# A change to a kernel

A Trainium2 kernel in raw Bass. Each change is traced through the code before it is run; then its result is given, and at the end why.

## The inputs

From the reference program:

~~~python
kernel_name = 'mk_xattn_ffn_d2_seqx_r4_0e161b'
~~~

The reference program's inputs, by name, type and shape:

~~~text
x: float32 [16, 128, 256]
ctx_1024: float32 [16, 128, 256]
mask_Bx1x1xS2_ik0: int32 [16, 1, 1, 128]
L0_xattn_Wq: float32 [256, 256]
L0_xattn_bq: float32 [256]
L0_xattn_Wk: float32 [256, 256]
L0_xattn_bk: float32 [256]
L0_xattn_Wv: float32 [256, 256]
L0_xattn_bv: float32 [256]
L0_xattn_gamma: float32 [256]
L0_xattn_beta: float32 [256]
L0_ffn_Wr: float32 [8, 256]
L0_ffn_br: float32 [8]
L0_ffn_Wl1: float32 [8, 256, 1024]
L0_ffn_bl1: float32 [8, 1024]
L0_ffn_Wl2: float32 [8, 512, 256]
L0_ffn_bl2: float32 [8, 256]
L0_ffn_biases_N: float32 [8]
L1_xattn_Wq: float32 [256, 1024]
L1_xattn_Wk: float32 [256, 1024]
L1_xattn_Wv: float32 [256, 1024]
L1_xattn_Wk_ip: float32 [256, 1024]
L1_xattn_Wv_ip: float32 [256, 1024]
L1_xattn_Wk_ap: float32 [256, 1024]
L1_xattn_Wv_ap: float32 [256, 1024]
L1_xattn_Wo: float32 [1024, 256]
L1_xattn_bo: float32 [256]
L1_xattn_rel_k: float32 [33, 64]
L1_xattn_rel_v: float32 [33, 64]
L1_xattn_alpha: float32 []
L1_xattn_beta: float32 []
L1_ffn_w1: float32 [1024, 256]
L1_ffn_conv_w: float32 [1024, 1, 3]
L1_ffn_conv_b: float32 [1024]
L1_ffn_w2: float32 [256, 1024]
~~~

## The kernel

This version passes the check below. Parts that the changes do not touch are left out, as marked.

~~~python
from contextlib import ExitStack
import itertools
import numpy as np
import concourse.bass as bass
from concourse import mybir
F32 = mybir.dt.float32
BF16 = mybir.dt.bfloat16
I32 = mybir.dt.int32
U32 = mybir.dt.uint32
ALU = mybir.AluOpType
ACT = mybir.ActivationFunctionType
X = mybir.AxisListType.X
P = 128
# ... lines 14 to 88 left out
def layer0(nc, t, shared):
    with ExitStack() as ctx:
        early, used = shared["early"], [0]
        def sb(name, shape, dt=F32):
            n = int(np.prod(shape[1:]))
            if dt != F32 or used[0] + n > early.shape[1]:
                return ctx.enter_context(nc.sbuf_tensor(name, shape, dt))
            a = early[:, used[0]:used[0] + n]
            used[0] += n
            if len(shape) == 3:
                a = a.rearrange("p (a b) -> p a b", a=shape[1])
            if len(shape) == 4:
                a = a.rearrange("p (a b c) -> p a b c", a=shape[1], b=shape[2])
            return a
# ... lines 103 to 111 left out
        ident, before, ones = cst("ident"), cst("before"), cst("ones")
# ... lines 113 to 178 left out
        S = [ps(f"a_S{j}", [P, MT0, P]) for j in range(HPT)]
# ... lines 180 to 297 left out
        def _(pool):
            nc.gpsimd.memset(zeros[:, :], 0.0).then_inc(s_setup, 1)
            nc.gpsimd.memset(shared["mhalf"][:, :], -0.5).then_inc(s_setup, 1)
# ... lines 301 to 305 left out
            def inverse_std(link, eps, ready, done, b, k):
# ... lines 307 to 309 left out
                nc.gpsimd.tensor_tensor(rstd[:, k, 1:2], rstd[:, k, 0:1], shared["mhalf"][:, :], ALU.pow).then_inc(done, 1)
# ... lines 311 to 354 left out
        def _(act):
# ... lines 356 to 378 left out
            def exps(b, p, h):
                act.wait_ge(g["s_max"], 2 * b + h + 1)
                since(act, g["p_mm"], 4 * (b - 1))
                for u in range(HPT // 2):
                    j = h * (HPT // 2) + u
                    for m in range(MT0):
                        ins = nc.scalar.activation(soft[p][h][:, u, m, :], S[j][:, m, :], ACT.Exp, bias=top[:, j, m:m + 1])
# ... lines 386 to 398 left out
            def exp_scores(b):
                act.wait_ge(g["score"], b + 1)
                nc.scalar.activation(escore[:, bass.ds(b, 1), :].rearrange("p o e -> p (o e)"), score[:, :], ACT.Exp,
# ... lines 402 to 735 left out
                    rows = rows_scaled(b - 2)
                if lists:
                    best = choose_best(best)
                if behind:
                    rows_out(b - 2, i - 1, p, rows)
                if lists:
                    best = choose_index(best)
                if behind:
                    rows_stats(b - 2, p)
                if lists:
                    choose(b - 3, choose_hot(b - 3, best))
                if behind:
                    rows_normal(b - 2, i - 1, p)
                if lists:
                    row = list_rows(b - 3, list_counts(b - 3))
                    list_slots(b - 3, i - 2 + p, 1 - p, list_sums(b - 3, row))
            by_batch(steps)(dve)
            dve.wait_ge(g["slot"], NB)
            dve.wait_ge(g["prefix"], NB)
            fin(nc.vector.tensor_tensor(count[:, :], base[:, :], cst("list"), ALU.subtract))
            nc.vector.tensor_copy(count_i[:, :], count[:, :]).then_inc(s_count, 1)
            fin(nc.vector.tensor_tensor(cmp16[:, :, :], count[:, :].unsqueeze(2).to_broadcast([P, NE, NB]),
                                        cst("sizes").unsqueeze(1).to_broadcast([P, NE, NB]), ALU.is_gt))
            fin(nc.vector.tensor_reduce(ntile[:, :], cmp16[:, :, :], X, ALU.add))
            fin(nc.vector.tensor_tensor(cmp8[:, :, :], cst("upto").rearrange("p (a b) -> p a b", a=NE),
                                        ntile[:, :].unsqueeze(1).to_broadcast([P, NE, NE]), ALU.mult))
            fin(nc.vector.tensor_reduce(tile_end[:, :], cmp8[:, :, :], X, ALU.add))
            fin(nc.vector.tensor_tensor(tile_start[:, :], tile_end[:, :], ntile[:, :], ALU.subtract))
            fin(nc.vector.scalar_tensor_tensor(shift[:, :], tile_start[:, :], -float(P), cst("list"), ALU.mult, ALU.add))
            fin(nc.vector.tensor_scalar(last[:, :], tile_end[:, NE - 1:NE], -1.0, None, ALU.add))
            fin(nc.vector.tensor_scalar(tt[:, :], cst("tiles"), last[:, 0:1], None, ALU.min))
            fin(nc.vector.tensor_tensor(cmpt[:, :, :], tile_end[:, :].unsqueeze(1).to_broadcast([P, N_TILES, NE]),
                                        tt[:, :].unsqueeze(2).to_broadcast([P, N_TILES, NE]), ALU.is_le))
            fin(nc.vector.tensor_reduce(te[:, :], cmpt[:, :, :], X, ALU.add))
            nc.vector.tensor_copy(shared["tile_expert"][:, :], te[:, :])
            fin(nc.vector.tensor_tensor(cmpt[:, :, :], cst("expert").unsqueeze(1).to_broadcast([P, N_TILES, NE]),
                                        te[:, :].unsqueeze(2).to_broadcast([P, N_TILES, NE]), ALU.is_equal))
            fin(nc.vector.tensor_tensor(cmpt[:, :, :], cmpt[:, :, :], shift[:, :].unsqueeze(1).to_broadcast([P, N_TILES, NE]), ALU.mult))
            fin(nc.vector.tensor_reduce(tr[:, :], cmpt[:, :, :], X, ALU.add))
            fin(nc.vector.scalar_tensor_tensor(tr[:, :], tt[:, :], float(P), tr[:, :], ALU.mult, ALU.add))
            nc.vector.tensor_copy(shared["tile_row"][:, :], tr[:, :])
            fin.end()
            for n in range(EARLY_HALVES - 4, EARLY_HALVES - 2):
                k, _, rows, bank = text_part(n)
                dve.wait_ge(text_mm, n + 1)
                dve.wait_ge(shared["s_text_out"][k], 16 * (n // TEXT_BANKS))
                nc.vector.tensor_copy(rows, bank).then_inc(text_dv, 1)
def experts(nc, t, shared):
    with ExitStack() as ctx:
        def sb(name, shape, dt=F32):
            return ctx.enter_context(nc.sbuf_tensor(name, shape, dt))
        def ps(name, shape, dt=F32):
            return ctx.enter_context(nc.psum_tensor(name, shape, dt))
        def sem(name):
            shared["semaphores"].append(nc.alloc_semaphore(name=name))
            return shared["semaphores"][-1]
        a, z = CONST_AT["ident"]
        ident = shared["const"][:, a:z]
        w1, w2, b1, b2 = (shared[n] for n in ("w1", "w2", "b1", "b2"))
        tile_expert, tile_row = shared["tile_expert"], shared["tile_row"]
        rows = [sb(f"b_rows{p}", [P, D]) for p in range(2)]
        rowsT = [sb(f"b_rowsT{p}", [P, KD, P]) for p in range(2)]
        gate = [sb(f"b_gate{p}", [P, KH, P]) for p in range(2)]
        hidT = [sb(f"b_hidT{p}", [P, KH, P]) for p in range(2)]
        bias = [sb(f"b_bias{p}", [P, 2 * KH]) for p in range(2)]
        own = [[sb(f"b_w{p}{h}", [P, KD, HE]) for h in range(2)] for p in range(2)]
        out = [sb(f"b_out{p}", [P, D]) for p in range(2)]
        zeros = sb("b_zeros", [P, BANDW])
        n = NB * TOPK
        chances, shifts = (sb(f"b_{a}", [P, n, NE])[:, :, :] for a in ("chances", "shifts"))
        val, moved = (sb(f"b_{a}", [P, NB, TOPK])[:, :, :] for a in ("val", "moved"))
        tot = sb("b_tot", [P, NB])[:, :]
        G = [ps(f"b_G{p}", [P, KH, P]) for p in range(2)]
        U = [ps(f"b_U{p}", [P, KH, P]) for p in range(2)]
        RT = ps("b_RT", [P, KD, P])
        Y = ps("b_Y", [P, D])
        s_b2 = sem("b_bias")
        s_zero = sem("b_zero")
        l_combine = sem("bl_combine")
        s_clear = sem("b_clear")
        s_in = [sem(f"b_in{p}") for p in range(2)]
        s_out = [sem(f"b_out_{p}") for p in range(2)]
        names = "rt_mm rt_sb g_mm u_mm bias_sb w_gate w_up silu hid y_mm y_sb"
        g = {n: sem("b_" + n) for n in names.split()}
        LOOP_FIRST, LOOP_TILES = 2, N_TILES - 3 - 4
        assert LOOP_TILES == 2 * LAYER1_PARTS == 2 * NH
        def by_tile(steps):
            def run(eng):
                for n in range(4):
                    steps(n, n // 2, n % 2)
                with eng.Fori(LOOP_FIRST, LOOP_FIRST + LOOP_TILES // 2) as i:
                    for p in range(2):
                        steps(i * 2 + p, i, p)
                for n in range(2 * LOOP_FIRST + LOOP_TILES, N_TILES):
                    steps(n, n // 2, n % 2)
            return run
        def there(n):
            return not isinstance(n, int) or 0 <= n < N_TILES
        block = ctx.enter_context(nc.Block())
        @block.sync
        def _(sp):
            def load(n, p):
                at = tile_row[0:1, n:n + 1] if isinstance(n, int) else tile_row[0:1, bass.ds(n, 1)]
                row = sp.value_load(at, min_val=0, max_val=NE * ROWS_E - P)
                since(sp, g["rt_mm"], n - 1)
                sp.dma_start(rows[p][:, :], t["lists"][bass.ds(row, P)]).then_inc(s_in[p], 16)
            def store(n, p):
                sp.wait_ge(g["y_sb"], n + 1)
                sp.dma_start(t["expert_out"][bass.ds(n * P, P)], out[p][:, :]).then_inc(s_out[p], 16)
            def steps(n, i, p):
                load(n, p)
                if there(n - 3):
                    store(n - 3, 1 - p)
                if not isinstance(n, int):
                    if p == 0:
                        shared["load_layer1"](sp, i - LOOP_FIRST)
                    else:
                        clear(sp, i - LOOP_FIRST)
            def clear(eng, h):
                eng.wait_ge(s_zero, 1)
                for d in t["prob_rows"]:
                    eng.dma_start(d[:, bass.ds(h, 1), :].rearrange("p o n -> p (o n)"), zeros[:, :]).then_inc(s_clear, 16)
            by_tile(steps)(sp)
            for n in range(N_TILES - 3, N_TILES):
                store(n, n % 2)
            sp.wait_ge(s_out[0], 16 * ((N_TILES + 1) // 2))
            sp.wait_ge(s_out[1], 16 * (N_TILES // 2))
            sp.wait_ge(s_clear, 16 * NH * len(t["prob_rows"]))
        @block.gpsimd
        def _(pool):
            for out in shared["s_text_out"]:
                pool.wait_ge(out, 16 * EARLY_HALVES // TEXT_BANKS)
            nc.gpsimd.memset(zeros[:, :], 0.0).then_inc(s_zero, 1)
        @block.scalar
        def _(act):
            def rows_sb(n, i, p):
                act.wait_ge(g["rt_mm"], n + 1)
                since(act, g["u_mm"], n - 1)
                nc.scalar.activation(rowsT[p][:, :, :], RT[:, :, :], ACT.Copy).then_inc(g["rt_sb"], 1)
            def activate(n, p):
                since(act, g["hid"], n - 1)
                act.wait_ge(g["bias_sb"], n + 1)
                apart(act, g["g_mm"], n + 1)
# ... lines 879 to 884 stand in the diff
            rows_sb(1, 0, 1)
            def steps(n, i, p):
                if there(n + 2):
                    rows_sb(n + 2, i + 1, p)
                if there(n + 1):
                    activate(n + 1, 1 - p)
                if isinstance(n, int) and n == 3:
                    at = 0
                    for s, m in SHORT:
                        act.dma_start(shared["short"][:, at:at + KD * NB * m], t[f"short_ctxT{s}"]).then_inc(shared["s_short"], 16)
                        at += KD * NB * m
            by_tile(steps)(act)
        def expert_of(eng, n):
            at = tile_expert[0:1, n:n + 1] if isinstance(n, int) else tile_expert[0:1, bass.ds(n, 1)]
            return eng.value_load(at, min_val=0, max_val=NE - 1)
        @block.tensor
        def _(pe):
            pe.wait_ge(shared["s_experts"], shared["experts_ready"])
            def transposes(n, i, p):
                pe.wait_ge(s_in[p], 16 * (i + 1))
                since(pe, g["rt_sb"], n)
                for c in range(KD):
                    ins = nc.tensor.transpose(RT[:, c, :], rows[p][:, c * P:(c + 1) * P], ident)
                ins.then_inc(g["rt_mm"], 1)
            def first_products(n, p, dst, h, weights, free, done):
                pe.wait_ge(weights, n + 1)
                pe.wait_ge(g["rt_sb"], n + 1)
                since(pe, free, n - 1)
                for m in range(KH):
                    for c in range(KD):
                        ins = nc.tensor.matmul(dst[p][:, m, :], own[p][h][:, c, m * P:(m + 1) * P], rowsT[p][:, c, :],
                                               start=(c == 0), stop=(c == KD - 1))
                ins.then_inc(done, 1)
            def gates(n, p):
                first_products(n, p, G, 0, g["w_gate"], g["silu"], g["g_mm"])
            def ups(n, p):
                first_products(n, p, U, 1, g["w_up"], g["hid"], g["u_mm"])
            transposes(0, 0, 0)
            gates(0, 0)
            transposes(1, 0, 1)
            ups(0, 0)
            def steps(n, i, p):
                if there(n + 1):
                    gates(n + 1, 1 - p)
                if there(n + 2):
                    transposes(n + 2, i + 1, p)
                if there(n + 1):
                    ups(n + 1, 1 - p)
                e = expert_of(pe, n)
                pe.wait_ge(g["hid"], n + 1)
                since(pe, g["y_sb"], n)
                for k in range(KH):
                    w = w2[:, bass.ds(e, 1), k, :].rearrange("p o n -> p (o n)")
                    ins = nc.tensor.matmul(Y[:, :], hidT[p][:, k, :], w, start=(k == 0), stop=(k == KH - 1))
                ins.then_inc(g["y_mm"], 1)
            by_tile(steps)(pe)
        @block.vector
        def _(dve):
            dve.wait_ge(shared["s_experts"], shared["experts_ready"])
            def combine():
                lk = Link(dve, l_combine, 8)
                lk.begin(0)
                onehot, weights = shared["onehot"], shared["weights"]
                flat = onehot[:, :, :, :].rearrange("p b k e -> p (b k) e")
                lk.add(nc.vector.tensor_tensor(chances.rearrange("p (b k) e -> p b k e", b=NB), onehot[:, :, :, :],
# ... lines 950 to 1067 left out
class Front:
    def __init__(self, nc, t, shared, sb):
# ... lines 1070 to 1072 left out
        self.nc, self.t, self.mhalf = nc, t, shared["mhalf"]
# ... lines 1074 to 1090 left out
    def inverse_std(self, pool, b):
        nc, rstd, agg, lk = self.nc, self.rstd, self.agg, Link(pool, self.l_pool, 2)
        since(pool, self.g["xn"], b)
        apart(pool, self.g["var"], b + 1)
        lk.begin(b)
        lk(nc.gpsimd.tensor_scalar(rstd[:, 0:1], agg[:, 1:2], EPS, None, ALU.add))
        lk(nc.gpsimd.tensor_tensor(rstd[:, 1:2], rstd[:, 0:1], self.mhalf[:, :], ALU.pow))
        nc.gpsimd.tensor_scalar(rstd[:, 2:3], agg[:, 0:1], rstd[:, 1:2], -1.0, ALU.mult, ALU.mult).then_inc(self.g["rstd"], 1)
    def whole_rows(self, pool, b, p):
        apart(pool, self.g["rnd"], b + 1)
        self.nc.gpsimd.tensor_scalar(self.xi[p][:, :], self.rnd[:, :], -ROUND, LEVELS, ALU.add, ALU.min).then_inc(self.g["xi"], 1)
    def normal(self, act, b, p):
        act.wait_ge(self.g["rstd"], b + 1)
        since(act, self.g["rnd"], b)
        self.nc.scalar.activation(self.xn[:, :], self.x_in[p][:, :], ACT.Identity, bias=self.rstd[:, 2:3], scale=self.rstd[:, 1:2])\
            .then_inc(self.g["xn"], 1)
    def rounded(self, act, b):
        act.wait_ge(self.g["inv1"], b + 1)
        since(act, self.g["xi"], b)
        self.nc.scalar.activation(self.rnd[:, :], self.xn[:, :], ACT.Identity, bias=self.round_up[:, 0:1], scale=self.inv1[:, 0:1])\
            .then_inc(self.g["rnd"], 1)
    def statistics(self, dve, b, i, p):
        lk = Link(dve, self.l_norm, 1)
        lk.begin(b)
        since(dve, self.g["var"], b)
        dve.wait_ge(self.s_in[p], 16 * (i + 1))
        done = lk.add(self.nc.vector.bn_stats(self.stat[:, :], self.x_in[p][:, :]))
        since(dve, self.g["rstd"], b)
        lk.wait(done)
        self.nc.vector.bn_aggr(self.agg[:, :], self.stat[:, :]).then_inc(self.g["var"], 1)
    def units(self, dve, b, p):
        nc, lk = self.nc, Link(dve, self.l_in, 2)
        lk.begin(b)
        dve.wait_ge(self.g["xn"], b + 1)
        lk(nc.vector.tensor_reduce(self.peak1[:, :], self.xn[:, :], X, ALU.max, apply_absolute_value=True))
        since(dve, self.g["row1_mm"], b - 1)
        lk(nc.vector.tensor_scalar(self.unit1[p][:, :], self.peak1[:, :], FLOOR, 1.0 / LEVELS, ALU.max, ALU.mult))
        since(dve, self.g["rnd"], b)
        nc.vector.reciprocal(self.inv1[:, :], self.unit1[p][:, :]).then_inc(self.g["inv1"], 1)
def attention1(nc, t, shared):
    with ExitStack() as ctx:
        def sb(name, shape, dt=F32):
            return ctx.enter_context(nc.sbuf_tensor(name, shape, dt))
        def ps(name, shape, dt=F32):
            return ctx.enter_context(nc.psum_tensor(name, shape, dt))
        def sem(name):
            shared["semaphores"].append(nc.alloc_semaphore(name=name))
            return shared["semaphores"][-1]
        const = shared["const"]
        def cst(name):
            a, z = CONST_AT[name]
            return const[:, a:z]
        ident = cst("ident")
        feed = shared["front"]
        weights = dict(shared["layer1"])
        weights["Wv2"] = sb("c_wv2", [P, KD, INNER])[:, :, :]
        weights["Wo"] = shared["b2"]
        assert NE == MT1
        wq, wo = weights["Wq"], weights["Wo"]
        wk, wv = ([weights[f"W{n}{s}"] for s in range(NS)] for n in "kv")
        relT = {n: sb(f"c_rel{n}T", [P, NREL]) for n in "kv"}
        relk = sb("c_steps_k", [P, 2 * NSTEP])
        steps_v = sb("c_steps_v", [P, DH1])
        first_row = sb("c_first_row", [P, DH1])
        first_v = sb("c_first_v", [P, P])
        bo = sb("c_bo", [P, D])
        alphas = sb("c_alphas", [P, 2])
        taps = sb("c_taps", [P, MH, 3])
        tanhs = sb("c_tanhs", [P, 2])
        coef = sb("c_coef", [P, NS, NH])
        wsum = sb("c_wsum", [P, 2])
        wscale = sb("c_wscale", [P, 2])
        two = range(2)
        wf, wunit = [weights[f"Wk{s}"].rearrange("p k n -> p (k n)") for s, _ in SHORT], shared["ffn_unit"]
        x_in = [sb(f"c_x{p}", [P, D]) for p in two]
        pick = [sb(f"c_pick{p}", [P, TOPK], I32) for p in two]
        picked = [[sb(f"c_y{p}{k}", [P, D]) for k in range(TOPK)] for p in two]
        x2 = [sb(f"c_x2{p}", [P, D]) for p in two]
        x2b = [sb(f"c_x2b{p}", [P, D]) for p in two]
        x3 = [sb(f"c_x3{p}", [P, D]) for p in two]
        stat = [sb(f"c_stat{p}", [P, 6]) for p in two]
        agg = [sb(f"c_agg{p}", [P, 2]) for p in two]
        rstd = [sb(f"c_rstd{p}", [P, 2]) for p in two]
        xn = [sb(f"c_xn{p}", [P, D]) for p in two]
        xT = sb("c_xT", [P, KD, P])
        qT = [sb(f"c_qT{p}", [P, MT1, P]) for p in two]
        cT = sb("c_cT", [P, KD, 2, TEXT])
        kT = sb("c_kT", [P, MT1, 2, P])
        v = [sb(f"c_v{p}", [P, INNER]) for p in two]
        relw = [sb(f"c_relw{h}", [P, HS, RELW]) for h in two]
        bias = [sb(f"c_bias{p}", [P, NH, TEXT]) for p in two]
        soft = [sb(f"c_soft{p}", [P, NH, P]) for p in two]
        spare = shared["short"]
        short_c, at = {}, 0
        for s, n in SHORT:
            short_c[s] = spare[:, at:at + KD * NB * n].rearrange("p (c n) -> p c n", c=KD)
            at += KD * NB * n
        text_c = [a[:, :, :].rearrange("p h n -> p (h n)") for a in bias]
        value_c = {0: text_c, **{s: [short_c[s][:, c, :] for c in range(KD)] for s, _ in SHORT}}
        short_k = [[v[h][:, k * BG * NSHORT:(k + 1) * BG * NSHORT] for k in two] for h in range(NGROUP)]
        top = sb("c_top", [P, NS, NH])
        total = sb("c_total", [P, NS, NH])
        share = sb("c_share", [P, NS, NH])
        pT = [sb(f"c_pT{k}", [P, 4, P]) for k in range(4)]
        short_v = [[pT[2 * k + w][:, :, :].rearrange("p h n -> p (h n)") for w in two] for k in two]
        far = sb("c_far", [P, NH, TEXT])
        band = [sb(f"c_band{p}", [P, NH, NSTEP]) for p in two]
        bandT = sb("c_bandT", [P, BT, P])
        attT = sb("c_attT", [P, MT1, P])
        S = ps("c_S", [P, NH, P])
        T = [ps(f"c_T{k}", [P, 512]) for k in two]
        O = [ps(f"c_O{h}", [P, MS, P]) for h in two]
        rel_d = [nc.dram_tensor(f"rel_windows{p}", (P, NH, RELW), F32, kind="Internal").ap() for p in two]
        prob_d = t["prob_rows"]
        short_kd = nc.dram_tensor("short_keys", (P, MT1, NB * NSHORT), F32, kind="Internal").ap()
        value_d = t["values"]
        s_w = sem("c_weights")
        s_short = shared["s_short"]
        s_text = sem("c_text_context")
        s_kout = [[sem(f"c_short_keys_out{h}{k}") for k in two] for h in range(NGROUP)]
        s_vout = [sem(f"c_short_values_out{k}") for k in two]
        s_kin = sem("c_short_keys_in")
        s_vin = [sem(f"c_values_in{p}") for p in two]
        s_ctx = sem("c_context")
        s_late = sem("c_late_weights")
        s_setup = sem("c_setup")
        s_alpha = sem("c_alpha")
        s_clear = sem("c_clear")
        s_steps = sem("c_rel_steps")
        s_fold = sem("c_fold")
        s_folded = sem("c_folded")
        s_ffn = sem("c_ffn_weights")
        s_sums = sem("c_ffn_sums")
        s_total = sem("c_ffn_total")
        l_ffn = sem("cl_ffn")
        s_in = [sem(f"c_in{p}") for p in two]
        s_pick = [sem(f"c_picked{p}") for p in two]
        s_relout = [sem(f"c_relout{h}") for h in two]
        s_relin = [sem(f"c_relin{p}") for p in two]
        s_pout = [sem(f"c_pout{p}") for p in two]
        s_pin = [sem(f"c_pin{p}") for p in two]
# ... lines 1232 to 1348 left out
        def _(pool):
# ... lines 1350 to 1360 left out
            def inverse_std(b, p):
# ... lines 1362 to 1364 left out
                nc.gpsimd.tensor_tensor(rstd[p][:, 1:2], rstd[p][:, 0:1], shared["mhalf"][:, :], ALU.pow).then_inc(g["rstd"], 1)
# ... lines 1366 to 1412 left out
        def _(act):
# ... lines 1414 to 1417 left out
                nc.scalar.activation(dst, view(T[k]), ACT.Copy, **kw).then_inc(g["emptied"], 1)
            def parts(m):
                return lambda bank: bank[:, :].rearrange("p (m n) -> p m n", m=m)
            def projected(dst, tiles):
                for a, z in tiles:
                    n = 2 * (z - a)
                    empty(dst[:, a:z, :, 0:TEXT].rearrange("p m q n -> p (m q) n"),
                          lambda bank: bank[:, 0:n * TEXT].rearrange("p (m n) -> p m n", m=n))
            def queries(p, halves):
                for u in halves:
                    empty(qT[p][:, u * MS:(u + 1) * MS, :], parts(MS), scale=SCALE1)
            def short_keys():
                def step(u, first):
                    for k in two:
                        m = u * 2 + k
                        for h in range(NGROUP):
                            turns.n = m * NGROUP + h
                            if not first:
                                act.wait_ge(s_kout[h][k], 16 * u)
                            empty(short_k[h][k], lambda bank: bank[:, 0:BG * NSHORT])
                        for h in range(NGROUP):
                            apart(act, g["emptied"], m * NGROUP + h + 1)
                            act.dma_start(short_kd[:, bass.ds(m, 1), h * BG * NSHORT:(h + 1) * BG * NSHORT].rearrange("p o n -> p (o n)"),
                                          short_k[h][k]).then_inc(s_kout[h][k], 16)
                step(0, True)
                with act.Fori(1, MT1 // 2) as u:
                    step(u, False)
                turns.n = NGROUP * MT1
            def values(tiles):
                for k in tiles:
                    s, a, z = VALUE_TILES[k]
                    since(act, s_vout[k % 2], 32 * ((k - EARLY_TILES) // 2))
                    for w in two:
                        empty(short_v[k % 2][w][0:z - a, :], lambda bank: bank[0:z - a, :])
                        act.wait_ge(g["emptied"], turns.n)
                        act.dma_start(value_d[s][a:z, w * 512:(w + 1) * 512], short_v[k % 2][w][0:z - a, :]).then_inc(s_vout[k % 2], 16)
            def rows():
                empty(xT[:, :, :], lambda bank: bank[:, 0:D].rearrange("p (c n) -> p c n", c=KD))
            def windows(b, i, p, halves, at):
                lo, hi = REL_LO + 1, REL_LO + NREL
                for h in halves:
                    n, k = turns.next()
                    act.wait_ge(g["filled"], n + 1)
                    since(act, s_relout[h], 16 * b)
                    r, w = T[k][:, 0:HS * NSTEP].rearrange("p (h r) -> p h r", h=HS), relw[h]
                    nc.scalar.activation(w[:, :, lo:hi], r, ACT.Copy)
                    nc.scalar.activation(w[:, :, hi:RELW], r[:, :, NSTEP - 1:NSTEP].to_broadcast([P, HS, RELW - hi]), ACT.Copy)\
                        .then_inc(g["emptied"], 1)
                    act.wait_ge(g["emptied"], n + 1)
                    since(act, s_relin[p], 16 * i)
                    act.dma_start(rel_d[p][:, h * HS:(h + 1) * HS, at:RELW], w[:, :, at:RELW]).then_inc(s_relout[h], 16)
            def exps(b, p, h):
                act.wait_ge(g["s_sub"], 2 * b + h + 1)
                hs = slice(h * HS, (h + 1) * HS)
                nc.scalar.activation(soft[p][:, hs, :], soft[p][:, hs, :], ACT.Exp).then_inc(g["s_exp"], 1)
            def bands():
                empty(bandT[:, :, :], parts(BT))
            def attended(b):
                since(act, g["y_mm"], b)
                for h in two:
                    act.wait_ge(g["o_mm"], 2 * b + h + 1)
                    nc.scalar.activation(attT[:, h * MS:(h + 1) * MS, :], O[h][:, :, :], ACT.Copy).then_inc(g["o_sb"], 1)
            def probs(k):
                empty(pT[k][:, :, :], parts(4))
            short_keys()
            values(range(EARLY_TILES, TEXT_TILES))
# ... lines 1484 to 1489 stand in the diff
                queries(q, two)
                windows(q, 0, q, two, 0)
            projected(kT, PAIR_TILES)
            values(range(FIRST_TILES, FIRST_TILES + 2))
            exps(0, 0, 0)
            values(range(FIRST_TILES + 2, FIRST_TILES + 4))
            exps(0, 0, 1)
            values(range(FIRST_TILES + 4, len(VALUE_TILES)))
            assert turns.n == TURNS_AHEAD
            for out in s_kout[0] + s_kout[1]:
                act.wait_ge(out, 16 * (MT1 // 2))
            def behind():
                for k in range(4):
                    probs(k)
            def steps(b, i, p, first, last):
                turns.begin(b, i, p)
                if isinstance(b, int) and b == 1:
                    for k in two:
                        act.wait_ge(s_vout[k], 32 * len(VALUE_TILES[EARLY_TILES:][k::2]))
                if not first:
                    behind()
                if there(b + 2):
                    rows()
                if not first:
                    exps(b, p, 0)
                if p == 1 and there(b + 2):
                    projected(kT, PAIR_TILES[:2])
                    exps(b, p, 1)
                    projected(kT, PAIR_TILES[2:])
                    queries(p, two)
                elif there(b + 2):
                    queries(p, (0,))
                    if not first:
                        exps(b, p, 1)
                    queries(p, (1,))
                else:
                    exps(b, p, 1)
                if not first:
                    bands()
                if there(b + 2):
                    windows(b + 2, i + 1, p, (0,), REL_LO + 1)
                if not first:
                    attended(b - 1)
                if there(b + 2):
                    windows(b + 2, i + 1, p, (1,), REL_LO + 1)
            by_batch(steps)(act)
            behind()
            feed.normal(act, 0, 0)
            bands()
# ... lines 1539 to 1544 stand in the diff
            turns = Turns()
            def turn():
                n, k = turns.next()
                since(pe, g["emptied"], n - 1)
                return n, T[k]
            def taken(n):
                pe.wait_ge(g["emptied"], n + 1)
            def transposes(parts):
                n, bank = turn()
                for j, part in enumerate(parts):
                    ins = nc.tensor.transpose(bank[0:part.shape[1], j * P:(j + 1) * P], part, ident)
                ins.then_inc(g["filled"], 1)
                return n
            def short_keys():
                for m in range(MT1):
                    for h in range(NGROUP):
                        _, bank = turn()
                        dst = bank[:, 0:BG * NSHORT].rearrange("p (b n) -> p b n", b=BG)
                        for s, n in SHORT:
                            a, z = (e - TEXT for e in STREAMS[s])
                            for c in range(KD):
                                ins = nc.tensor.matmul(dst[:, :, a:z], wk[s][:, c, m * P:(m + 1) * P],
                                                       short_c[s][:, c, h * BG * n:(h + 1) * BG * n].rearrange("p (b n) -> p b n", b=BG),
                                                       start=(c == 0), stop=(c == KD - 1))
                        ins.then_inc(g["filled"], 1)
            def values(tiles):
                for s, a, z in tiles:
                    for w in two:
                        n, bank = turn()
                        for c in range(KD):
                            ins = nc.tensor.matmul(bank[0:z - a, :], value_c[s][c][:, a:z], wv[s][:, c, w * 512:(w + 1) * 512],
                                                   start=(c == 0), stop=(c == KD - 1))
                        ins.then_inc(g["filled"], 1)
            def rows(b, p):
                pe.wait_ge(g["xn"], b + 1)
                return transposes([xn[p][:, c * P:(c + 1) * P] for c in range(KD)])
            def projected(weight):
                for first_tile, end in PAIR_TILES:
                    n, bank = turn()
                    dst = bank[:, 0:(end - first_tile) * 2 * TEXT].rearrange("p (m q n) -> p m q n", q=2, n=TEXT)
                    for m in range(first_tile, end):
                        for c in range(KD):
                            ins = nc.tensor.matmul(dst[:, m - first_tile, :, :], weight[:, c, m * P:(m + 1) * P], cT[:, c, :, :],
                                                   start=(c == 0), stop=(c == KD - 1))
                    ins.then_inc(g["filled"], 1)
            def queries(n_rows):
                taken(n_rows)
                for u in two:
                    n, bank = turn()
                    for j in range(MS):
                        m = u * MS + j
                        for c in range(KD):
                            ins = nc.tensor.matmul(bank[:, j * P:(j + 1) * P], wq[:, c, m * P:(m + 1) * P], xT[:, c, :],
                                                   start=(c == 0), stop=(c == KD - 1))
                    ins.then_inc(g["filled"], 1)
            def context(i):
                pe.wait_ge(s_ctx, 32 * (i + 1))
            def distances(p):
                for u in two:
                    n, bank = turn()
                    for j in range(MS):
                        ins = nc.tensor.matmul(bank[:, j * 2 * NSTEP:(j + 1) * 2 * NSTEP], qT[p][:, u * MS + j, :], relk[:, :],
                                               start=True, stop=True)
                    ins.then_inc(g["filled"], 1)
            def scores(b, i, p, h):
# ... lines 1610 to 1834 left out
def feed_forward(nc, t, shared, out):
    with ExitStack() as ctx:
        def sb(name, shape, dt=F32):
            return ctx.enter_context(nc.sbuf_tensor(name, shape, dt))
# ... lines 1839 to 1943 left out
        def _(act):
# ... lines 1945 to 1952 left out
            def activate(b, p, half):
# ... lines 1954 to 1957 left out
                for m, _, region in tiles_of(half):
                    ins = nc.scalar.activation(act_h[p][:, m // 2, :, m % 2], region, ACT.Silu, bias=cbias[:, m:m + 1])
# ... lines 1960 to 2052 left out
                if there(b):
                    scales(b)
                if there(b - 1):
                    output(b - 1)
            by_batch(steps)(pe)
        @block.vector
        def _(dve):
            out_l = Link(dve, l_out, 1)
            def hidden(b, p):
                dve.wait_ge(g["h_mm"], b + 1)
                dve.wait_ge(g["row1_sb"], b + 1)
                since(dve, g["cv_mm"], 2 * (b - 1))
                nc.vector.tensor_tensor(hp[p][:, :, 1:P + 1], H[:, :, :], row1[:, :].unsqueeze(1).to_broadcast([P, MH, P]), ALU.mult)\
                    .then_inc(g["h"], 1)
            def highest(b, p):
                dve.wait_ge(g["silu"], 2 * b + 2)
                since(dve, g["tt_mm"], b)
                nc.vector.tensor_reduce(top[:, :], act_h[p][:, :, :, :].rearrange("p a n u -> p n a u"), mybir.AxisListType.XY, ALU.max, apply_absolute_value=True)\
                    .then_inc(g["top"], 1)
            def scales(b, p):
                out_l.begin(b)
                dve.wait_ge(g["tt_mm"], b + 1)
                out_l(nc.vector.tensor_reduce(peak2[:, :], TT, X, ALU.max))
                since(dve, g["step"], b)
                nc.vector.tensor_scalar(unit2[:, :], peak2[:, :], FLOOR, 1.0 / LEVELS, ALU.max, ALU.mult).then_inc(g["unit2"], 1)
                dve.wait_ge(g["unit2"], b + 1)
                since(dve, g["row2_mm"], b)
                nc.vector.reciprocal(inv2[:, :], unit2[:, :]).then_inc(g["inv2"], 1)
            def scaled(b, p):
                dve.wait_ge(g["row2_sb"], b + 1)
                nc.vector.tensor_tensor(act_h[p][:, :, :, :], act_h[p][:, :, :, :],
                                        row2[:, :].unsqueeze(1).unsqueeze(3).to_broadcast([P, MH // 2, P, 2]), ALU.mult)\
                    .then_inc(g["scaled"], 1)
            def whole_columns(b, p):
                dve.wait_ge(g["rounded"], b + 1)
                since(dve, g["y_mm"], b)
                nc.vector.tensor_scalar(gi[:, :, :], whole[:, :, :], -ROUND, LEVELS, ALU.add, ALU.min).then_inc(g["gi"], 1)
            dve.wait_ge(s_pad, 4)
            def steps(b, i, p):
                if there(b - 1):
                    scaled(b - 1, 1 - p)
                if there(b):
                    highest(b, p)
                if there(b + 2):
                    hidden(b + 2, p)
                if there(b):
                    scales(b, p)
                if there(b - 1):
                    whole_columns(b - 1, 1 - p)
                if there(b + 5):
                    front.statistics(dve, b + 5, i + 2 + p, 1 - p)
                if there(b + 4):
                    front.units(dve, b + 4, p)
            by_batch(steps)(dve)
def layer1(nc, t, shared, out):
    attention1(nc, t, shared)
    feed_forward(nc, t, shared, out)
def release_semaphores(nc, shared):
    nc.clear_and_free_semaphores(shared["semaphores"])
    nc.all_engine_barrier()
    shared["semaphores"] = []
def build(nc, t, out, phases="ABC"):
    with ExitStack() as ctx:
        def sb(name, shape, dt=F32):
            return ctx.enter_context(nc.sbuf_tensor(name, shape, dt))
# ... lines 2118 to 2123 stand in the diff
            "slots": sb("slots", [P, NB, TOPK]),
            "weights": sb("weights", [P, NB, TOPK]),
            "tile_rows": sb("tile_rows", [P, NB, TOPK], I32),
            "tile_expert": sb("tile_expert", [P, N_TILES], I32),
            "tile_row": sb("tile_row", [P, N_TILES], I32),
            "semaphores": [],
            "s_experts": ctx.enter_context(nc.semaphore("s_experts")),
            "s_layer1": ctx.enter_context(nc.semaphore("s_layer1")),
            "s_short": ctx.enter_context(nc.semaphore("s_short")),
            "short": sb("short_context", [P, KD * NB * NSHORT]),
            "s_text_out": [ctx.enter_context(nc.semaphore(f"s_text_out{k}")) for k in range(TEXT_BANKS)],
            "early": sb("early", [P, len(L1_EARLY) * KD * INNER + NE * D]),
        }
        size = KD * INNER
        shared["layer1"] = weights = {}
        for n, name in enumerate(L1_EARLY):
            weights[name] = shared["early"][:, n * size:(n + 1) * size].rearrange("p (k n) -> p k n", n=INNER)
        def load_layer1(eng, part):
            n = len(L1_EARLY) * size // LAYER1_PARTS
            eng.dma_start(shared["early"][:, bass.ds(part * n, n)], t["L1_early"][:, bass.ds(part * n, n)]).then_inc(shared["s_layer1"], 16)
        shared["load_layer1"] = load_layer1
        shared["b2"] = shared["early"][:, len(L1_EARLY) * size:].rearrange("p (e d) -> p e d", e=NE)
        t["lists"] = nc.dram_tensor("expert_lists", (NE * ROWS_E, D), F32, kind="Internal").ap()
        t["expert_out"] = nc.dram_tensor("expert_out", (N_TILES * P, D), F32, kind="Internal").ap()
        t["x1"] = nc.dram_tensor("rows_after_attention", (NB, P, D), F32, kind="Internal").ap()
        t["x3"] = nc.dram_tensor("rows_after_attention_1", (NB, P, D), F32, kind="Internal").ap()
        t["values"] = [nc.dram_tensor(f"values{s}", (NB * n, INNER), F32, kind="Internal").ap() for s, n in enumerate(ROWS_OF)]
        t["prob_rows"] = [nc.dram_tensor(f"prob_rows{p}", (P, NH, BANDW), F32, kind="Internal").ap() for p in range(2)]
        with ExitStack() as moe:
            for name, shape in (("w1", [P, NE, KD, 2 * HE]), ("w2", [P, NE, KH, D]), ("b1", [P, NE, 2 * KH])):
                shared[name] = moe.enter_context(nc.sbuf_tensor("moe_" + name, shape, F32))
            def load_experts(eng, e, half):
                s = shared["s_experts"]
                def one(a):
                    return a[bass.ds(e, 1)]
                rows = slice(half * P, (half + 1) * P)
                eng.dma_start(shared["w1"][:, bass.ds(e, 1), half, :], one(t["L0_Wl1"])[:, rows].rearrange("e p n -> p e n")).then_inc(s, 16)
                ks = slice(half * KH // 2, (half + 1) * KH // 2)
                eng.dma_start(shared["w2"][:, bass.ds(e, 1), ks, :].rearrange("p o k n -> p (o k) n"),
                              one(t["L0_Wl2"])[:, half * HE // 2:(half + 1) * HE // 2].rearrange("e (k p) n -> p (e k) n", p=P)).then_inc(s, 16)
            shared["experts_ready"] = 16 * 4 * NE
            shared["load_experts"] = load_experts
            layer0(nc, t, shared)
            release_semaphores(nc, shared)
            experts(nc, t, shared)
        shared["ffn"] = [sb(f"ffn_w{k}", [P, W_N // P], BF16)[:, :] for k in range(2)]
        shared["tap"] = sb("ffn_tap", [P, MH, 3, HALF])
        shared["ffn_unit"] = sb("ffn_unit", [P, 2])
        shared["front"] = Front(nc, t, shared, sb)
        layer1(nc, t, shared, out)
def transposed_context(a):
    a = a.reshape(-1, KD, P).transpose(2, 1, 0)
    return a.reshape(P, -1)
def crossed_halves(a):
    a = a.reshape(2, MH // 2, 2, HALF, -1)
    return np.stack([a[0], a[1][:, ::-1]]).reshape(HID, -1)
def layout1(L1_xattn_Wq, L1_xattn_Wk, L1_xattn_Wv, L1_xattn_Wk_ip, L1_xattn_Wv_ip, L1_xattn_Wk_ap, L1_xattn_Wv_ap, L1_xattn_Wo,
            L1_xattn_bo, L1_xattn_rel_k, L1_xattn_rel_v, L1_xattn_alpha, L1_xattn_beta, L1_ffn_w1, L1_ffn_conv_w, L1_ffn_conv_b,
            L1_ffn_w2):
    early = {"Wq": L1_xattn_Wq, "Wk0": L1_xattn_Wk, "Wk1": L1_xattn_Wk_ip, "Wk2": L1_xattn_Wk_ap, "Wv0": L1_xattn_Wv, "Wv1": L1_xattn_Wv_ip}
    return {
        "L1_early": np.stack([early[n].reshape(KD, P, INNER) for n in L1_EARLY]).transpose(2, 0, 1, 3).reshape(P, -1),
        "L1_Wv0": L1_xattn_Wv, "L1_Wv2": L1_xattn_Wv_ap, "L1_Wo": L1_xattn_Wo, "L1_bo": L1_xattn_bo,
        "L1_relk": np.concatenate([L1_xattn_rel_k.T] * 2), "L1_relv": np.concatenate([L1_xattn_rel_v.T] * 2),
        "L1_relv_rows": np.concatenate([L1_xattn_rel_v[1:]] * BH), "L1_relv_first": L1_xattn_rel_v[0],
        "L1_alphas": np.stack([L1_xattn_alpha, L1_xattn_beta]),
# ... lines 2190 to 2221 left out
~~~

## The check

Each version is built for the chip and then run in the instruction-level simulator with its race detector on. The run must end, and the outputs must be finite and agree with the reference within bounds. A version can fail by a data race, a semaphore race, a deadlock, NaN or inf, wrong values, a read of memory that it has not written, or a refusal by the build. The simulator fills memory that was never written with NaN and refuses most reads of bytes that still belong to an earlier tile.

## Change 1, to the kernel above

~~~diff
--- before.py
+++ after.py
@@ -879,6 +879,7 @@
                 for m in range(KH):
                     ins = nc.scalar.activation(gate[p][:, m, :], G[p][:, m, :], ACT.Silu, bias=bias[p][:, m:m + 1])
                 ins.then_inc(g["silu"], 1)
+            nc.scalar.activation(shared["warm"][:, :], shared["mhalf"][:, :], ACT.Silu)
             rows_sb(0, 0, 0)
             act.dma_start(b2, t["L0_bl2"].partition_broadcast(P)).then_inc(s_b2, 16)
             activate(0, 0)
@@ -1484,6 +1485,7 @@
             act.wait_ge(s_clear, 3)
             act.wait_ge(s_w, W_READY)
             nc.scalar.activation(tanhs[:, :], alphas[:, :], ACT.Tanh).then_inc(s_setup, 1)
+            nc.scalar.activation(shared["warm"][:, :], shared["mhalf"][:, :], ACT.Exp)
             for q in two:
                 rows()
                 values((TEXT_TILES + q,))
@@ -1539,6 +1541,7 @@
             act.wait_ge(feed.s_round, 1)
             feed.rounded(act, 0)
             attended(NB - 1)
+            nc.scalar.activation(shared["warm"][:, :], shared["mhalf"][:, :], ACT.Silu)
         @block.tensor
         def _(pe):
             pe.wait_ge(shared["s_layer1"], 16 * LAYER1_PARTS)
@@ -2118,6 +2121,7 @@
         shared = {
             "const": sb("const", [P, CONST_W]),
             "mhalf": sb("mhalf", [P, 1]),
+            "warm": sb("warm", [P, 1]),
             "onehot": sb("onehot", [P, NB, TOPK, NE]),
             "escore": sb("escore", [P, NB, NE]),
             "shift": sb("shift", [P, NE]),
~~~

### Trace

1. The hunks in order.
   - Hunk 1, `experts`, ScalarE: before `rows_sb(0, 0, 0)` a Silu activation reads `shared["mhalf"]` and writes `shared["warm"]`. No semaphore.
   - Hunk 2, `attention1`, ScalarE: after the Tanh into `tanhs`, an Exp with the same operands. No semaphore.
   - Hunk 3, `attention1`, ScalarE: after `attended(NB - 1)`, a Silu with the same operands. No semaphore.
   - Hunk 4, `build`: `"warm": sb("warm", [P, 1])`, fp32, 4 bytes per partition, in the outermost stack.

2. Names and scope. `shared` is a parameter of both `experts` and `attention1`, and the dictionary in `build` is filled before either is called. "warm" is in it before the first use. The added lines sit at the body level of `_(act)`, so each runs once, outside any `Fori`.

3. Operands. Both are SBUF, [P, 1], fp32, all 128 partitions, start partition 0. ScalarE reads and writes SBUF. Silu is already used with `bias=bias[p][:, m:m + 1]`, and an activation with no bias is already used as `nc.scalar.activation(soft[p][:, hs, :], soft[p][:, hs, :], ACT.Exp)`. With scale 1 and bias 0 the input is -0.5: Silu gives about -0.19 and Exp about 0.61. Both are finite.

4. Is `mhalf` written before hunk 1 reads it? The writer is `nc.gpsimd.memset(shared["mhalf"][:, :], -0.5).then_inc(s_setup, 1)` in `layer0`. `build` then runs `layer0(nc, t, shared)`, `release_semaphores(nc, shared)` with `nc.all_engine_barrier()`, and only then `experts(nc, t, shared)`. The memset is far behind that barrier, and a later Pool `pow` consumes its bytes too. The bytes are written and ordered.

5. Does anything write `mhalf` while the new reads run? In `attention1` the printed uses are reads: `inverse_std` gives it to `tensor_tensor` as second input, and `Front` keeps `self.mhalf` for the same purpose. These reads of `mhalf` in SBUF need no order against each other. It is a separate allocation in the outermost stack, so no later tile takes its bytes.

6. Who else touches `warm`? Only the three activations. It is never read, so neither NaN from fresh memory nor a stale value can come out of it. What remains is write after write on one engine.

7. Writes one and two. Is the first write known complete before the second? In `experts` the next ScalarE instruction is `rows_sb(0, 0, 0)`, which increments `rt_sb`; PE waits for it before the gates, whose `g_mm` ScalarE awaits in `activate`. The Trainium skill states that ScalarE's queue is strict FIFO; that a later increment also covers an earlier plain activation is what `windows` uses, where two activations write `w`, only the second increments `emptied`, and for these two writes the DMA waits for that alone. The chain from the first write through `rt_sb` and `g_mm` returns to ScalarE long before `attention1`.

8. Writes two and three. After hunk 2 comes `rows()`, which calls `empty` and increments `emptied`; then `values((TEXT_TILES + q,))` runs `act.wait_ge(g["emptied"], turns.n)` before its DMA. ScalarE itself has waited on an increment issued after write two, before any trip of `by_batch`. Write three sits after the whole loop.

9. Do counts shift? `emptied`, `filled`, `s_setup`, `silu`, `o_sb` and the `turns` counter: none of the added lines has `.then_inc` or calls `turns.next()`. The Tanh still carries its own `s_setup` increment, and hunk 2 goes after it. In hunk 1 the `.then_inc(g["silu"], 1)` above belongs to `ins` inside `activate`, untouched. Every wait still meets its old numbers.

10. PSUM and deadlock. No added line touches PSUM, so `S`, `T`, `O`, `G`, `U` and `RT` keep their access order. None adds a wait, so no new cycle can form; they only take ScalarE time, and the kernel's order rests on semaphores.

11. Activation tables. Could a forced set leave a later function without its table? The Trainium skill says the compiler back end places a load before every activation that needs one, so values of later Silu, Exp and Copy do not depend on what ran before.

12. Space. The growth is 4 bytes per partition plus any padding. The shapes depend on constants in left-out lines, so the total cannot be formed.

13. Weighing. The riskiest new access is the repeated unsynchronised write to `warm`; `act.wait_ge(g["emptied"], turns.n)` closes the second pair and the `rt_sb` to `g_mm` chain the first. No value that reaches an output changes. A small doubt stays over unseen space. The forecast is a pass.

Verdict before the run: it passes the check (chance of passing: 93 in 100).

### Result

The version passed the check. It also gave the right result on a Trainium2 chip.

## Why change 1 passed

A near version failed with a data race:

~~~text
RaceCondition: Single-core race (core 0)
WRITE(b_warm) without proper synchronization with prior op READ(a_text_v3) that updates s_text_out3 to 32, but this WRITE only waited on s_text_out3 >= 16. The prior op is SDMA packets on HWDGE queue of Activation (qActDynamicHW) engines 0,1,2,3,4,5,6,7,8,9,10,11,12,13,14,15 (#15 on engine 0).
Prior Instruction I-1523 : ACT DMACopy wait:S[a_text_sb]>=6 out=[dt.float32@values0_set+393728:[[1024, 128], [1, 512]]] in=[dt.float32@a_text_v3_set:[[512, 128], [1, 512]]] queue=qActDynamicHW mode=Copy oob_is_err=True cce_op=AluOpType.bypass single_packet=False ant_dge_precooked=True  update:S[s_text_out3]+=16
[cut]
~~~

From that version to this one:

~~~diff
--- before.py
+++ after.py
@@ -802,5 +802,4 @@
         out = [sb(f"b_out{p}", [P, D]) for p in range(2)]
         zeros = sb("b_zeros", [P, BANDW])
-        warm = sb("b_warm", [P, 1])
         n = NB * TOPK
         chances, shifts = (sb(f"b_{a}", [P, n, NE])[:, :, :] for a in ("chances", "shifts"))
@@ -881,5 +880,5 @@
                     ins = nc.scalar.activation(gate[p][:, m, :], G[p][:, m, :], ACT.Silu, bias=bias[p][:, m:m + 1])
                 ins.then_inc(g["silu"], 1)
-            nc.scalar.activation(warm[:, :], shared["mhalf"][:, :], ACT.Silu)
+            nc.scalar.activation(shared["warm"][:, :], shared["mhalf"][:, :], ACT.Silu)
             rows_sb(0, 0, 0)
             act.dma_start(b2, t["L0_bl2"].partition_broadcast(P)).then_inc(s_b2, 16)
@@ -1163,5 +1162,4 @@
         wsum = sb("c_wsum", [P, 2])
         wscale = sb("c_wscale", [P, 2])
-        warm = sb("c_warm", [P, 1])
         two = range(2)
         wf, wunit = [weights[f"Wk{s}"].rearrange("p k n -> p (k n)") for s, _ in SHORT], shared["ffn_unit"]
@@ -1488,5 +1486,5 @@
             act.wait_ge(s_w, W_READY)
             nc.scalar.activation(tanhs[:, :], alphas[:, :], ACT.Tanh).then_inc(s_setup, 1)
-            nc.scalar.activation(warm[:, :], shared["mhalf"][:, :], ACT.Exp)
+            nc.scalar.activation(shared["warm"][:, :], shared["mhalf"][:, :], ACT.Exp)
             for q in two:
                 rows()
@@ -1544,5 +1542,5 @@
             feed.rounded(act, 0)
             attended(NB - 1)
-            nc.scalar.activation(warm[:, :], shared["mhalf"][:, :], ACT.Silu)
+            nc.scalar.activation(shared["warm"][:, :], shared["mhalf"][:, :], ACT.Silu)
         @block.tensor
         def _(pe):
@@ -2124,4 +2122,5 @@
             "const": sb("const", [P, CONST_W]),
             "mhalf": sb("mhalf", [P, 1]),
+            "warm": sb("warm", [P, 1]),
             "onehot": sb("onehot", [P, NB, TOPK, NE]),
             "escore": sb("escore", [P, NB, NE]),
~~~

The place that could break is the first Silu in `experts`, which runs with no wait in front of it, just after `layer0` frees its buffers. Its destination is `shared["warm"]`, made by `"warm": sb("warm", [P, 1])` in `build`'s outermost stack before `layer0` is called. Those bytes are live for the whole kernel, so no buffer of `layer0` can own them and no copy out of `layer0` can still be reading them.

The near version wrote `warm = sb("b_warm", [P, 1])`, allocated inside `experts`. The message names the pair: that write against I-1523, an ACT-queue DMA reading `a_text_v3`. That DMA takes `s_text_out3` to 32, while the write had waited only for 16. Likely `b_warm` was placed on freed bytes of `a_text_v3`.

The barrier in `release_semaphores` did not count as waiting for that DMA. The deciding rule comes from the message, and the Trainium skill agrees: a DMA's data is known finished at its semaphore's full count, not at a lower one. In `experts` the printed wait for `s_text_out` is Pool's, ahead of the memset of `zeros`; it does not hold ScalarE. Whether I-1523 would still be reading at that moment on a chip is not run.

The trace in hindsight. The forecast was right, but the decisive danger was only half met. Step 1 records that `warm` lies in the outermost stack, and step 5 draws the needed consequence, but for `mhalf`. Step 6 asks who touches `warm` by name, never who might still use its bytes, and step 13 ranks repeated writes as the riskiest access instead of the lifetime of the buffer.

Step 7 rests partly on the unprinted body of `apart` for the wait on `g_mm`. Step 12 left the space total open; the pass settles that it fits, and settles for the simulator that the three unsynchronised writes to `warm` raise no race. The chip run gave the right result.

To carry over. When a scratch write with no wait is added at the start of a phase, check which buffer's bytes it may inherit and whether the writing engine has waited for the full count of every DMA still reading them; an engine barrier did not count as that wait here.
